# LayerNorm transformer layers: block-sparse linear, routed bias, attention, gated feed-forward

A Trainium2 kernel in raw Bass, and a series of changes to it. Each change is traced through the code, then its result is given.

The kernel keeps `x` (16 tiles of 128 tokens by 512) in SBUF and updates it through a block-sparse linear layer, a routed expert bias, attention and a feed-forward layer. Each stage opens an `nc.Block()` with one instruction stream per engine, and only counted semaphores order the streams. In the tile-by-tile stages, `skewed` staggers each compute engine's loop: a static prologue, a `Fori` with two tiles per trip, and a static tail, with most buffers held as two halves selected by tile parity. The matmuls of most stages split operands into a high and a low part and sum the three products in `PASSES`. Each `LayerNorm` runs its statistics on the vector engine and its power on GpSimd, and `consts`, raised once by the `affine_select` that fills `ident`, serves as its `ready` semaphore.

## The inputs

The reference program's inputs, by name, type and shape:

~~~text
L0_attn_data: float32 [8, 256, 512]
L0_attn_mask: int32 [512, 512]
L0_attn_weight: float32 [512, 512]
L0_attn_bias: float32 [512]
L0_ffn_router_weight: float32 [64, 512]
L0_ffn_router_bias: float32 [64]
L0_ffn_expert_bias: float32 [64, 512]
L1_attn_Wq: float32 [4096, 512]
L1_attn_Wk_down: float32 [256, 512]
L1_attn_Wv_down: float32 [256, 512]
L1_attn_Wk_up: float32 [1024, 256]
L1_attn_Wv_up: float32 [1024, 256]
L1_attn_Wo: float32 [512, 4096]
L1_ffn_gate_w: float32 [1376, 512]
L1_ffn_up_w: float32 [1376, 512]
L1_ffn_down_w: float32 [512, 1376]
L1_ffn_gate_scale: float32 []
L1_ffn_up_scale: float32 []
L1_ffn_down_scale: float32 []
~~~

## The kernel

This version passes the check below. Parts that the changes do not touch are left out, as marked.

~~~python
from contextlib import ExitStack
import concourse.bass as bass
from concourse import mybir
F32 = mybir.dt.float32
F32R = mybir.dt.float32r
I32 = mybir.dt.int32
ALU = mybir.AluOpType
ACT = mybir.ActivationFunctionType
AX_X = mybir.AxisListType.X
P = 128
HID = 512
KC = HID // P
BATCH, SEQ = 8, 256
TOKENS = BATCH * SEQ
TILES = TOKENS // P
EXPERTS = 64
BLOCK = 32
EPS = 1e-5
KV_HEADS = 8
GROUP = 4
HEAD = 128
LATENT = 32
PAIRS = BATCH // 2
PAIR = 2 * SEQ
SCALE = float(HEAD) ** -0.5
MASKED = -1.0e30
INTER = 1376
CHUNKS = -(-INTER // P)
GROUPS = TILES // 4
HI, LO = 0, 1
PASSES = ((HI, HI), (LO, HI), (HI, LO))
def known(t):
    return isinstance(t, int)
def skewed(eng, depth, body):
    first = depth + depth % 2 + 2
    for i in range(first):
        body(i, i % 2, lambda k, i=i: i - k >= 0)
    with eng.Fori(first // 2, TILES // 2) as j:
        for par in range(2):
            body(2 * j + par, par, lambda k: True)
    for i in range(TILES, TILES + depth):
        body(i, i % 2, lambda k, i=i: i - k < TILES)
class LayerNorm:
    def __init__(self, sb, sem, name, half, ready):
        self.bn = sb(f"bn_{name}", [P, 2, 6])
        self.mv = sb(f"mv_{name}", [P, 2, 2])
        self.mean = sb(f"mean_{name}", [P, TILES])
        self.ve = sb(f"ve_{name}", [P, TILES])
        self.rstd = sb(f"rstd_{name}", [P, TILES])
        self.half = half
        self.ready = ready
        self.bn_done = sem(f"bn_done_{name}")
        self.mv_done = sem(f"mv_done_{name}")
        self.ve_done = sem(f"ve_done_{name}")
        self.rstd_done = sem(f"rstd_done_{name}")
    def stats(self, dve, src, t, par):
        dve.bn_stats(self.bn[:, par, :], src).then_inc(self.bn_done, 1)
    def aggregate(self, dve, t, par):
        wait_alone(dve, self.bn_done, t + 1, self.ready)
        dve.bn_aggr(self.mv[:, par, :], self.bn[:, par, :]).then_inc(self.mv_done, 1)
    def variance(self, dve, t, par):
        dve.wait_ge(self.mv_done, t + 1)
        dve.tensor_copy(self.mean[:, bass.ds(t, 1)], self.mv[:, par, 0:1])
        dve.tensor_scalar(self.ve[:, bass.ds(t, 1)], self.mv[:, par, 1:2], EPS, None, ALU.add).then_inc(self.ve_done, 1)
    def power(self, pool, t):
        pool.wait_ge(self.ve_done, t + 1)
        pool.tensor_tensor(self.rstd[:, bass.ds(t, 1)], self.ve[:, bass.ds(t, 1)], self.half, ALU.pow).then_inc(self.rstd_done, 1)
    def apply(self, dve, out, src, t):
        dve.wait_ge(self.ve_done, t + 1)
        dve.wait_ge(self.rstd_done, t + 1)
        return dve.tensor_scalar(out, src, self.mean[:, bass.ds(t, 1)], self.rstd[:, bass.ds(t, 1)], ALU.subtract, ALU.mult)
def wait_alone(eng, done, value, ready):
    if not known(value):
        eng.lower_val(value)
    eng.wait_ge(ready, 1)
    eng.wait_ge(done, value)
def hi_part(act, parts, src):
    return act.activation(parts[HI], src, ACT.Copy)
def lo_part(dve, parts, src):
    return dve.tensor_tensor(parts[LO], src, parts[HI].bitcast(F32), ALU.subtract)
def build(nc, x_in, mask_t, w0_t, bias0, router_t, router_bias, expert_bias, kv_down_t, k_up_t, v_up_t,
          wq_g, wo_g, gate_c, up_c, down_c, scales, out):
    whole = ExitStack()
    def sem(name):
        return whole.enter_context(nc.semaphore(name))
    def sb(name, shape, dt=F32, stack=whole):
        return stack.enter_context(nc.sbuf_tensor(name, shape, dt))
    def ps(name, shape, stack):
        return stack.enter_context(nc.psum_tensor(name, shape, F32))
    def split(name, shape, stack=whole):
        return [sb(name + "_hi", shape, F32R, stack), sb(name + "_lo", shape, F32R, stack)]
    k_scr = nc.dram_tensor("k_scratch", [KV_HEADS, 2, P, TOKENS], F32, kind="Internal").ap()
    v_scr = nc.dram_tensor("v_scratch", [KV_HEADS, PAIRS, 2, P, 4, HEAD], F32, kind="Internal").ap()
    with whole:
        x = sb("x", [P, TILES, HID])
        ident = sb("ident", [P, P])
        half = sb("half", [P, 1])
        consts = sem("consts")
        ln = [LayerNorm(sb, sem, f"ln{n}", half[:, 0:1], consts) for n in range(4)]
        block_sparse_linear(nc, sem, sb, ps, split, x, ident, half, consts, ln[0], x_in, mask_t, w0_t, bias0)
        routed_bias(nc, sem, sb, ps, split, x, ident, ln[1], router_t, router_bias, expert_bias)
        with ExitStack() as held:
            h3 = split("h3", [P, KC, TOKENS], held)
            normalize_for_attention(nc, sem, sb, ps, x, ident, ln[2], h3)
            keys_and_values(nc, sem, sb, ps, split, ident, h3, kv_down_t, k_up_t, v_up_t, k_scr, v_scr)
            attention(nc, sem, sb, ps, split, x, ident, h3, wq_g, wo_g, k_scr, v_scr)
        feed_forward(nc, sem, sb, ps, split, x, ident, ln[3], gate_c, up_c, down_c, scales, out)
def block_sparse_linear(nc, sem, sb, ps, split, x, ident, half, consts, ln, x_in, mask_t, w0_t, bias0):
    with ExitStack() as st:
        mask = sb("mask", [P, KC, HID], I32, st)
        w_raw = sb("w0_raw", [P, KC, HID], F32, st)
        w0 = split("w0", [P, KC, HID], st)
        bias = sb("bias0", [P, HID], F32, st)
# ... lines 114 to 118 left out
        ps_t = ps("a_ps_t", [P, 2, HID], st)
        ps_y = ps("a_ps_y", [P, 2, HID], st)
        ps_b = ps("a_ps_b", [P, HID], st)
        x_loaded = [sem(f"a_x_loaded{n}") for n in range(2)]
        mask_loaded, w_loaded, bias_loaded = sem("a_mask_loaded"), sem("a_w_loaded"), sem("a_bias_loaded")
        block_zeroed = sem("a_block_zeroed")
        zeroed, const_done = sem("a_zeroed"), sem("a_const_done")
        rows_done, blocks_done, on_done, masked = sem("a_rows_done"), sem("a_blocks_done"), sem("a_on_done"), sem("a_masked")
        w_hi_done, w_lo_done = sem("a_w_hi_done"), sem("a_w_lo_done")
        h_done, t_done, hi_done, lo_done = sem("a_h_done"), sem("a_t_done"), sem("a_hi_done"), sem("a_lo_done")
        y_done, xb_done, x_done = sem("a_y_done"), sem("a_xb_done"), sem("a_x_done")
        with nc.Block() as block:
            @block.sync
            def _(sp):
                def load(t, par):
                    if not known(t) or t >= 2:
                        sp.wait_ge(x_loaded[par], 8 * (t - par))
                    sp.dma_start(x[:, bass.ds(t, 1), :], x_in[bass.ds(t * P, P), :].rearrange("(a p) f -> p a f", a=1)).then_inc(x_loaded[par], 16)
                load(0, 0)
                load(1, 1)
                with sp.Fori(1, TILES // 2) as j:
                    load(2 * j, 0)
                    load(2 * j + 1, 1)
            @block.scalar
            def _(act):
                act.dma_start(mask[:, :, :], mask_t.rearrange("(c p) n -> p c n", p=P)).then_inc(mask_loaded, 16)
                act.dma_start(w_raw[:, :, :], w0_t.rearrange("(c p) n -> p c n", p=P)).then_inc(w_loaded, 16)
                act.dma_start(bias[:, :], bias0.partition_broadcast(P)).then_inc(bias_loaded, 16)
                act.wait_ge(masked, 1)
                hi_part(act, [w[:, :, :] for w in w0], w_raw[:, :, :]).then_inc(w_hi_done, 1)
                def body(i, par, live):
                    if live(1):
                        t, pt = i - 1, (par - 1) % 2
                        act.wait_ge(t_done, t + 1)
                        if not known(t) or t >= 2:
                            act.wait_ge(y_done, t - 1)
                        hi_part(act, [p[:, :, :] for p in ht[pt]], ps_t[:, pt, :].rearrange("p (c n) -> p c n", c=KC)).then_inc(hi_done, 1)
                skewed(act, 1, body)
            @block.gpsimd
            def _(pool):
                pool.memset(half[:, :], -0.5).then_inc(zeroed, 1)
                pool.memset(ident[:, :], 0.0).then_inc(zeroed, 1)
                pool.wait_ge(zeroed, 2)
                pool.affine_select(out=ident[:, :], in_=ident[:, :], compare_op=ALU.not_equal, fill=1.0, base=0,
                                   pattern=[[-1, P]], channel_multiplier=1).then_inc(consts, 1)
                pool.wait_ge(consts, 1)
                pool.wait_ge(bias_loaded, 16)
                def body(i, par, live):
                    if live(0):
                        ln.power(pool, i)
                    if live(1):
                        t = i - 1
                        pool.wait_ge(h_done, t + 1)
                        pool.tensor_tensor(x[:, bass.ds(t, 1), :].rearrange("p a f -> p (a f)"), x[:, bass.ds(t, 1), :].rearrange("p a f -> p (a f)"), bias[:, :], ALU.add).then_inc(xb_done, 1)
                skewed(pool, 1, body)
            @block.vector
            def _(dve):
                dve.memset(same_block[:, :], 0.0).then_inc(block_zeroed, 1)
                dve.wait_ge(block_zeroed, 1)
                for q in range(0, P, BLOCK):
                    last = dve.memset(same_block[q:q + BLOCK, q:q + BLOCK], 1.0)
                last.then_inc(const_done, 1)
                dve.wait_ge(mask_loaded, 16)
                dve.tensor_reduce(row_sums[:, :], mask[:, :, :].rearrange("p c (n b) -> p (c n) b", b=BLOCK), AX_X, ALU.add).then_inc(rows_done, 1)
                dve.wait_ge(blocks_done, 1)
                dve.tensor_scalar(block_on[:, :], ps_b[:, 0:KC * HID // BLOCK], 0.0, None, ALU.is_gt).then_inc(on_done, 1)
                dve.wait_ge(w_loaded, 16)
                dve.wait_ge(on_done, 1)
                w_blocks = w_raw[:, :, :].rearrange("p c (n b) -> p (c n) b", b=BLOCK)
                dve.tensor_tensor(w_blocks, w_blocks, block_on[:, :].unsqueeze(2).to_broadcast([P, KC * HID // BLOCK, BLOCK]), ALU.mult).then_inc(masked, 1)
                dve.wait_ge(w_hi_done, 1)
                lo_part(dve, [w[:, :, :] for w in w0], w_raw[:, :, :]).then_inc(w_lo_done, 1)
                def body(i, par, live):
                    if live(3):
                        t, pt = i - 3, (par - 3) % 2
                        dve.wait_ge(y_done, t + 1)
                        dve.wait_ge(xb_done, t + 1)
                        xt = x[:, bass.ds(t, 1), :].rearrange("p a f -> p (a f)")
                        dve.tensor_tensor(xt, ps_y[:, pt, :], xt, ALU.add).then_inc(x_done, 1)
                    if live(0):
                        dve.wait_ge(x_loaded[par], 8 * (i - par) + 16)
                        ln.stats(dve, x[:, bass.ds(i, 1), :], i, par)
                    if live(2):
                        t, pt = i - 2, par
                        dve.wait_ge(hi_done, t + 1)
                        lo_part(dve, [p[:, :, :] for p in ht[pt]], ps_t[:, pt, :].rearrange("p (c n) -> p c n", c=KC)).then_inc(lo_done, 1)
                    if live(0):
                        ln.aggregate(dve, i, par)
                    if live(1):
                        t, pt = i - 1, (par - 1) % 2
                        if not known(t) or t >= 2:
                            dve.wait_ge(t_done, t - 1)
                        ln.apply(dve, h[:, pt, :], x[:, bass.ds(t, 1), :].rearrange("p a f -> p (a f)"), t).then_inc(h_done, 1)
                    if live(0):
                        ln.variance(dve, i, par)
                skewed(dve, 3, body)
            @block.tensor
            def _(pe):
                pe.wait_ge(rows_done, 1)
                pe.wait_ge(const_done, 1)
                pe.matmul(ps_b[:, 0:KC * HID // BLOCK], same_block[:, :], row_sums[:, :], start=True, stop=True).then_inc(blocks_done, 1)
                pe.wait_ge(w_lo_done, 1)
                pe.wait_ge(consts, 1)
                def body(i, par, live):
                    if live(2):
                        t, pt = i - 2, par
                        pe.wait_ge(lo_done, t + 1)
                        if not known(t) or t >= 2:
                            pe.wait_ge(x_done, t - 1)
                        for c in range(KC):
                            for n, (a, b) in enumerate(PASSES):
                                last = pe.matmul(ps_y[:, pt, :], ht[pt][a][:, c, :], w0[b][:, c, :],
                                                 start=(c == 0 and n == 0), stop=(c == KC - 1 and n == 2))
                        last.then_inc(y_done, 1)
                    if live(1):
                        t, pt = i - 1, (par - 1) % 2
                        pe.wait_ge(h_done, t + 1)
                        if not known(t) or t >= 2:
                            pe.wait_ge(lo_done, t - 1)
                        for c in range(KC):
                            last = pe.transpose(ps_t[:, pt, c * P:(c + 1) * P], h[:, pt, c * P:(c + 1) * P], ident[:, :])
                        last.then_inc(t_done, 1)
                skewed(pe, 2, body)
def routed_bias(nc, sem, sb, ps, split, x, ident, ln, router_t, router_bias, expert_bias):
    with ExitStack() as st:
        router = sb("router", [P, KC, EXPERTS], F32, st)
        r_bias = sb("r_bias", [P, EXPERTS], F32, st)
        e_bias = sb("e_bias", [P, HID], F32, st)
        h = sb("h1", [P, 2, HID], F32, st)
# ... lines 248 to 270 left out
        with nc.Block() as block:
            @block.sync
            def _(sp):
                sp.dma_start(router[:, :, :], router_t.rearrange("(c p) n -> p c n", p=P)).then_inc(loaded, 16)
                sp.dma_start(r_bias[:, :], router_bias.partition_broadcast(P)).then_inc(loaded, 16)
                sp.dma_start(e_bias[0:EXPERTS, :], expert_bias).then_inc(loaded, 16)
            @block.gpsimd
            def _(pool):
                pool.memset(e_bias[EXPERTS:P, :], 0.0).then_inc(zeroed, 1)
                pool.wait_ge(zeroed, 1)
                pool.memset(chosen[:, :, EXPERTS:P], 0.0).then_inc(zeroed, 1)
                def body(i, par, live):
                    if live(0):
                        ln.power(pool, i)
                skewed(pool, 0, body)
            @block.scalar
            def _(act):
                def body(i, par, live):
                    if live(3):
                        t, pt = i - 3, (par - 3) % 2
                        act.wait_ge(ct_done, t + 1)
                        if not known(t) or t >= 2:
                            act.wait_ge(mix_done, t - 1)
                        act.activation(chosen_t[:, pt, :], ps_c[:, pt, 0:P], ACT.Copy).then_inc(ctc_done, 1)
                    if live(1):
                        t, pt = i - 1, (par - 1) % 2
                        act.wait_ge(t_done, t + 1)
                        if not known(t) or t >= 2:
                            act.wait_ge(l_done, t - 1)
                        act.activation(ht[:, pt, :], ps_t[:, pt, :], ACT.Copy).then_inc(ht_done, 1)
                    if live(2):
                        t, pt = i - 2, par
                        act.wait_ge(max_done, t + 1)
                        if not known(t) or t >= 2:
                            act.wait_ge(chosen_done, t - 1)
                        act.activation(e[:, pt, :], logits[:, pt, :], ACT.Exp, bias=neg_max[:, pt:pt + 1],
                                       accum_out=total[:, pt:pt + 1]).then_inc(exp_done, 1)
                skewed(act, 3, body)
            @block.vector
            def _(dve):
                dve.wait_ge(loaded, 48)
                dve.wait_ge(zeroed, 2)
                def body(i, par, live):
                    tile = lambda t: x[:, bass.ds(t, 1), :].rearrange("p a f -> p (a f)")
                    if live(5):
                        t5, p5 = i - 5, (par - 5) % 2
                        if not known(t5) or t5 >= 1:
                            dve.wait_ge(u_done, t5)
                        ln.apply(dve, hh[:, :], tile(t5), t5).then_inc(hh_done, 1)
                    if live(3):
                        t3, p3 = i - 3, (par - 3) % 2
                        wait_alone(dve, exp_done, t3 + 1, ln.ready)
                        dve.max(top[:, p3, :], e[:, p3, :]).then_inc(top_done, 1)
                    if live(5):
                        dve.wait_ge(hh_done, t5 + 1)
                        dve.wait_ge(mix_done, t5 + 1)
                        if not known(t5) or t5 >= 1:
                            dve.wait_ge(x_done, t5)
                        dve.wait_ge(inv_done, t5 + 1)
                        dve.scalar_tensor_tensor(mix[:, :], hh[:, :], top_sum[:, bass.ds(t5, 1)], ps_m[:, p5, :], ALU.mult, ALU.add).then_inc(u_done, 1)
                    if live(3):
                        wait_alone(dve, top_done, t3 + 1, ln.ready)
                        dve.match_replace(rest[:, p3, :], top[:, p3, :], e[:, p3, :], 0.0).then_inc(rest_done, 1)
                    if live(5):
                        dve.wait_ge(u_done, t5 + 1)
                        dve.scalar_tensor_tensor(tile(t5), mix[:, :], inv_total[:, bass.ds(t5, 1)], tile(t5), ALU.mult, ALU.add).then_inc(x_done, 1)
                    if live(0):
                        ln.stats(dve, x[:, bass.ds(i, 1), :], i, par)
                    if live(3):
                        dve.reduce_sum(top_sum[:, bass.ds(t3, 1)], top[:, p3, :], AX_X)
                        dve.reciprocal(inv_total[:, bass.ds(t3, 1)], total[:, p3:p3 + 1]).then_inc(inv_done, 1)
                        dve.wait_ge(rest_done, t3 + 1)
                        if not known(t3) or t3 >= 2:
                            dve.wait_ge(ct_done, t3 - 1)
                        dve.tensor_tensor(chosen[:, p3, 0:EXPERTS], e[:, p3, :], rest[:, p3, :], ALU.subtract).then_inc(chosen_done, 1)
                    if live(0):
                        ln.aggregate(dve, i, par)
                    if live(2):
                        t, pt = i - 2, par
                        dve.wait_ge(l_done, t + 1)
                        if not known(t) or t >= 2:
                            dve.wait_ge(exp_done, t - 1)
                        dve.tensor_tensor(logits[:, pt, :], ps_l[:, pt, 0:EXPERTS], r_bias[:, :], ALU.add).then_inc(lb_done, 1)
                    if live(1):
                        t, pt1 = i - 1, (par - 1) % 2
                        if not known(t) or t >= 2:
                            dve.wait_ge(t_done, t - 1)
                        ln.apply(dve, h[:, pt1, :], tile(t), t).then_inc(h_done, 1)
                    if live(2):
                        t, pt = i - 2, par
                        dve.wait_ge(lb_done, t + 1)
                        dve.tensor_reduce(neg_max[:, pt:pt + 1], logits[:, pt, :], AX_X, ALU.max, negate=True).then_inc(max_done, 1)
                    if live(0):
                        ln.variance(dve, i, par)
                skewed(dve, 5, body)
            @block.tensor
            def _(pe):
                pe.wait_ge(loaded, 48)
                pe.wait_ge(zeroed, 2)
                def body(i, par, live):
                    if live(4):
                        t, pt = i - 4, par
                        pe.wait_ge(ctc_done, t + 1)
                        if not known(t) or t >= 2:
                            pe.wait_ge(u_done, t - 1)
                        pe.matmul(ps_m[:, pt, :], chosen_t[:, pt, :], e_bias[:, :], start=True, stop=True).then_inc(mix_done, 1)
                    if live(2):
                        t, pt = i - 2, par
                        pe.wait_ge(ht_done, t + 1)
                        if not known(t) or t >= 2:
                            pe.wait_ge(lb_done, t - 1)
                        for c in range(KC):
                            last = pe.matmul(ps_l[:, pt, 0:EXPERTS], ht[:, pt, c * P:(c + 1) * P], router[:, c, :],
                                             start=(c == 0), stop=(c == KC - 1))
                        last.then_inc(l_done, 1)
                    if live(3):
                        t, pt = i - 3, (par - 3) % 2
                        pe.wait_ge(chosen_done, t + 1)
                        if not known(t) or t >= 2:
                            pe.wait_ge(ctc_done, t - 1)
                        pe.transpose(ps_c[:, pt, 0:P], chosen[:, pt, :], ident[:, :]).then_inc(ct_done, 1)
                    if live(1):
                        t, pt = i - 1, (par - 1) % 2
                        pe.wait_ge(h_done, t + 1)
                        if not known(t) or t >= 2:
                            pe.wait_ge(ht_done, t - 1)
                        for c in range(KC):
                            last = pe.transpose(ps_t[:, pt, c * P:(c + 1) * P], h[:, pt, c * P:(c + 1) * P], ident[:, :])
                        last.then_inc(t_done, 1)
                skewed(pe, 4, body)
def normalize_for_attention(nc, sem, sb, ps, x, ident, ln, h3):
    with ExitStack() as st:
        h = sb("h2", [P, 2, HID], F32, st)
        ps_t = ps("c_ps_t", [P, 2, HID], st)
        h_done, t_done, hi_done, lo_done = sem("c_h_done"), sem("c_t_done"), sem("c_hi_done"), sem("c_lo_done")
        def transposed(pt):
            return ps_t[:, pt, :].rearrange("p (c n) -> p c n", c=KC)
        with nc.Block() as block:
            @block.gpsimd
            def _(pool):
                def body(i, par, live):
                    if live(0):
                        ln.power(pool, i)
                skewed(pool, 0, body)
            @block.scalar
            def _(act):
                def body(i, par, live):
                    if live(1):
                        t, pt = i - 1, (par - 1) % 2
                        act.wait_ge(t_done, t + 1)
                        hi_part(act, [p[:, :, bass.ds(t * P, P)] for p in h3], transposed(pt)).then_inc(hi_done, 1)
                skewed(act, 1, body)
            @block.vector
            def _(dve):
                def body(i, par, live):
                    if live(0):
                        ln.stats(dve, x[:, bass.ds(i, 1), :], i, par)
                    if live(2):
                        t, pt = i - 2, par
                        dve.wait_ge(hi_done, t + 1)
                        lo_part(dve, [p[:, :, bass.ds(t * P, P)] for p in h3], transposed(pt)).then_inc(lo_done, 1)
                    if live(0):
                        ln.aggregate(dve, i, par)
                    if live(1):
                        t, pt = i - 1, (par - 1) % 2
                        if not known(t) or t >= 2:
                            dve.wait_ge(t_done, t - 1)
                        ln.apply(dve, h[:, pt, :], x[:, bass.ds(t, 1), :].rearrange("p a f -> p (a f)"), t).then_inc(h_done, 1)
                    if live(0):
                        ln.variance(dve, i, par)
                skewed(dve, 2, body)
            @block.tensor
            def _(pe):
                def body(i, par, live):
                    if live(1):
                        t, pt = i - 1, (par - 1) % 2
                        pe.wait_ge(h_done, t + 1)
                        if not known(t) or t >= 2:
                            pe.wait_ge(lo_done, t - 1)
                        for c in range(KC):
                            last = pe.transpose(ps_t[:, pt, c * P:(c + 1) * P], h[:, pt, c * P:(c + 1) * P], ident[:, :])
                        last.then_inc(t_done, 1)
                skewed(pe, 1, body)
def kv_tasks():
# ... lines 455 to 462 left out
def keys_and_values(nc, sem, sb, ps, split, ident, h3, kv_down_t, k_up_t, v_up_t, k_scr, v_scr):
    SPAN = 4 * SEQ
    BANKS, STAGES = 8, 4
# ... lines 466 to 473 left out
    with ExitStack() as st:
# ... lines 475 to 495 left out
        def freed(eng, n):
            before = n - BANKS
            if before >= 0:
                if before in down_count:
                    eng.wait_ge(z_done, down_count[before])
                else:
                    eng.wait_ge(lo_done, lo_count[before])
        def outlet(n):
            kind, quad, a, b = tasks[n]
# ... lines 505 to 509 left out
        with nc.Block() as block:
            @block.sync
            def _(sp):
                for n, (src, _) in enumerate(pieces):
                    if n >= 2:
                        sp.wait_ge(w_lo_done, n - 1)
                    sp.dma_start(raw[:, n % 2, :], src).then_inc(raw_loaded[n % 2], 16)
                for k, n in enumerate(stage_order):
                    kind, quad, a, b = tasks[n]
                    sp.wait_ge(lo_done, lo_count[n])
                    if k >= STAGES:
                        sp.wait_ge(stored[k % STAGES], 32 * (k // STAGES))
                    for part in (HI, LO):
                        src = stage[k % STAGES][part][:, :].bitcast(F32)
                        if kind == "K":
                            pair = 2 * quad + a
                            sp.dma_start(k_scr[b, part, :, pair * PAIR:(pair + 1) * PAIR], src).then_inc(stored[k % STAGES], 16)
                        else:
                            pair = 2 * quad + a // 4
                            sp.dma_start(v_scr[4 * b:4 * b + 4, pair, part, :, a % 4, :].rearrange("g p d -> p g d"),
                                         src.rearrange("p (g d) -> p g d", g=4)).then_inc(stored[k % STAGES], 16)
                for k in range(STAGES):
                    sp.wait_ge(stored[k], 32 * (len(stage_order) // STAGES))
            @block.scalar
            def _(act):
                for n, (_, parts) in enumerate(pieces):
                    act.wait_ge(raw_loaded[n % 2], 16 * (n // 2 + 1))
                    hi_part(act, parts, raw[:, n % 2, :]).then_inc(w_hi_done, 1)
                for n, (kind, quad, a, b) in enumerate(tasks):
                    act.wait_ge(task_done, n + 1)
                    if kind == "Z":
                        before = [at[("C", q, jp, 1)] for q, jp in [(quad, a // 2 - 2) if a >= 4 else (quad - 1, a // 2 + 2)] if q >= 0]
                        if before:
                            act.wait_ge(task_done, before[0] + 1)
                        act.activation(z[:, a // 2 % 2, :, a % 2, :].rearrange("p h (t l) -> p h t l", t=2),
                                       bank[:, n % BANKS, :].rearrange("p (t h l) -> p h t l", t=2, h=KV_HEADS), ACT.Copy).then_inc(z_done, 1)
                    else:
                        if kind == "C" and quad == 1:
                            act.wait_ge(task_done, at[("K", 0, 1, KV_HEADS - 1) if a < 2 else ("V", 0, 7, 1)] + 1)
                        k = stage_count.get(n, 0)
                        if k >= STAGES:
                            act.wait_ge(stored[k % STAGES], 32 * (k // STAGES))
                        parts, src = outlet(n)
                        hi_part(act, parts, src).then_inc(hi_done, 1)
            @block.vector
            def _(dve):
                for n, (_, parts) in enumerate(pieces):
                    dve.wait_ge(w_hi_done, n + 1)
                    lo_part(dve, parts, raw[:, n % 2, :]).then_inc(w_lo_done, 1)
                for k, n in enumerate(hi_order):
                    dve.wait_ge(hi_done, k + 1)
                    parts, src = outlet(n)
                    lo_part(dve, parts, src).then_inc(lo_done, 1)
# ... lines 563 to 597 left out
def attention(nc, sem, sb, ps, split, x, ident, h3, wq_g, wo_g, k_scr, v_scr):
    HEADS = 2 * GROUP
    with ExitStack() as st:
# ... lines 601 to 627 left out
        UNITS = PAIRS * KV_HEADS
        LAST = KV_HEADS - 1
        def groups(eng, group):
            group(0, True, False)
            with eng.Fori(1, LAST) as g:
                group(g, False, False)
            group(LAST, False, True)
        with nc.Block() as block:
            @block.sync
            def _(sp):
                def load_raw(src, sets):
                    if not known(sets) or sets >= 1:
                        sp.wait_ge(w_lo, 4 * sets)
                    sp.dma_start(raw[:, :, :], src).then_inc(raw_loaded, 16)
                def group(g, first, last):
                    for p in range(PAIRS):
                        u = PAIRS * g + p
                        if not (first and p == 0):
                            sp.wait_ge(s_done, HEADS * u)
                        for part in (HI, LO):
                            sp.dma_start(k[part][:, :].bitcast(F32), k_scr[bass.ds(g, 1), part, :, p * PAIR:(p + 1) * PAIR].rearrange("a p n -> p (a n)")).then_inc(k_loaded, 16)
                        if not (first and p == 0):
                            sp.wait_ge(pv_done, 4 * u)
                        for part in (HI, LO):
                            sp.dma_start(v[part][:, :, :].bitcast(F32), v_scr[bass.ds(g, 1), p, part, :, :, :].rearrange("a p t d -> p (a t) d")).then_inc(v_loaded, 16)
                        if p == 0:
                            load_raw(wo_g[bass.ds(g, 1), :, :, :].rearrange("a p h n -> p (a h) n"), 2 * g + 1)
                        if p == 1 and not last:
                            load_raw(wq_g[bass.ds(g + 1, 1), :, :, :].rearrange("a p c n -> p (a c) n"), 2 * g + 2)
                load_raw(wq_g[0, :, :, :], 0)
                groups(sp, group)
            @block.gpsimd
            def _(pool):
                pool.memset(causal[:, :], 0.0).then_inc(mask_zero, 1)
                pool.wait_ge(mask_zero, 1)
                pool.affine_select(out=causal[:, P:2 * P], in_=causal[:, P:2 * P], compare_op=ALU.is_ge, fill=MASKED, base=0,
                                   pattern=[[-1, P]], channel_multiplier=1).then_inc(mask_done, 1)
                def group(g, first, last):
                    for p in range(PAIRS):
                        for b in range(2):
                            for h in range(GROUP):
                                wait_alone(pool, inv_done, HEADS * (PAIRS * g + p) + GROUP * b + h + 1, mask_done)
                                pool.tensor_scalar(prob[:, b, h, 0:P], prob[:, b, h, 0:P], inv_sum[:, b, h, 0:1], 1.0, ALU.mult, ALU.mult)
                                pool.tensor_scalar(prob[:, b, h, P:3 * P], prob[:, b, h, P:3 * P], inv_sum[:, b, h, 1:2], 1.0,
                                                   ALU.mult, ALU.mult).then_inc(normed, 1)
                groups(pool, group)
# ... lines 674 to 907 left out
def feed_forward(nc, sem, sb, ps, split, x, ident, ln, gate_c, up_c, down_c, scales, out):
    with ExitStack() as st:
# ... lines 910 to 927 left out
        LAST = GROUPS - 1
        weights = (gate, up, down)
        FLIP = 2 * CHUNKS
        def groups(eng, group):
            group(0, True, False)
            with eng.Fori(1, LAST) as g:
                group(g, False, False)
            group(LAST, False, True)
# ... lines 936 to 939 left out
        with nc.Block() as block:
            @block.sync
            def _(sp):
                sp.dma_start(scale[:, :], scales.partition_broadcast(P)).then_inc(scale_loaded, 16)
                for c in range(CHUNKS):
                    for n, src in enumerate((gate_c, up_c, down_c)):
                        if c:
                            sp.wait_ge(w_lo, 3 * (c - 1) + n + 1)
                        sp.dma_start(raw[n][:, :], src[c, :, :]).then_inc(raw_loaded[n], 16)
                def group(g, first, last):
                    for tt in range(4):
                        t = 4 * g + tt
                        sp.wait_ge(x_done, t + 1)
                        sp.dma_start(out[bass.ds(t * P, P), :].rearrange("(a p) f -> p a f", a=1), x[:, bass.ds(t, 1), :]).then_inc(stored, 16)
                groups(sp, group)
                sp.wait_ge(stored, 16 * TILES)
            @block.gpsimd
            def _(pool):
                def group(g, first, last):
                    for tt in range(4):
                        ln.power(pool, 4 * g + tt)
                groups(pool, group)
            @block.scalar
            def _(act):
                def flipped(g):
                    for tt in range(4):
                        act.wait_ge(t_done, 4 * g + tt + 1)
                        ring = tt if known(g) and g == 0 else (FLIP + tt) % 4
                        hi_part(act, [w[:, :, tt * P:(tt + 1) * P] for w in ht], ps_r[:, ring, :].rearrange("p (c n) -> p c n", c=KC)).then_inc(h_hi, 1)
                def weight_hi(c):
                    for n, w in enumerate(weights):
                        act.wait_ge(raw_loaded[n], 16 * (c + 1))
                        hi_part(act, piece(w, c), raw[n][:, :]).then_inc(w_hi, 1)
                def group(g, first, last):
                    for c in range(CHUNKS):
                        at = CHUNKS * g + c
                        if first and c + 1 < CHUNKS:
                            weight_hi(c + 1)
                        act.wait_ge(gate_done, at + 1)
                        if not (first and c == 0):
                            act.wait_ge(inner_lo, at)
                        act.activation(act_buf[:, :], ps_r[:, 2 * c % 4, :], ACT.Silu, scale=scale[:, 0:1]).then_inc(silu_done, 1)
                        act.wait_ge(prod_done, at + 1)
                        if c >= 2:
                            act.wait_ge(down_used, (CHUNKS - 1) * g + c - 1)
                        elif not first:
                            act.wait_ge(y_done, 4 * g)
                        hi_part(act, [w[:, :] for w in inner[c % 2]], act_buf[:, :]).then_inc(inner_hi, 1)
                    if not last:
                        flipped(g + 1)
                act.wait_ge(scale_loaded, 16)
                weight_hi(0)
                flipped(0)
                groups(act, group)
            @block.vector
            def _(dve):
                def normalize(g, tt):
# ... lines 997 to 1002 left out
                    if not known(g) or g >= 1:
                        dve.wait_ge(t_done, 4 * (g - 1) + tt + 1)
                    ln.apply(dve, h[:, tt, :], tile, t).then_inc(h_done, 1)
                def flipped(g):
                    for tt in range(4):
# ... lines 1008 to 1014 left out
                def group(g, first, last):
                    for c in range(CHUNKS):
# ... lines 1017 to 1023 left out
                        dve.scalar_tensor_tensor(act_buf[:, :], ps_r[:, (2 * c + 1) % 4, :], scale[:, 1:2], act_buf[:, :],
                                                 ALU.mult, ALU.mult).then_inc(prod_done, 1)
                        dve.wait_ge(inner_hi, at + 1)
                        lo_part(dve, [w[:, :] for w in inner[c % 2]], act_buf[:, :]).then_inc(inner_lo, 1)
                    if not last:
                        flipped(g + 1)
                    for tt in range(4):
                        t = 4 * g + tt
                        dve.wait_ge(y_done, t + 1)
                        tile = x[:, bass.ds(t, 1), :].rearrange("p a f -> p (a f)")
                        dve.scalar_tensor_tensor(tile, ps_y[:, tt, :], scale[:, 2:3], tile, ALU.mult, ALU.add).then_inc(x_done, 1)
                dve.wait_ge(scale_loaded, 16)
                for tt in range(4):
# ... lines 1037 to 1041 left out
            def _(pe):
                def flip(g):
                    for tt in range(4):
                        pe.wait_ge(h_done, 4 * g + tt + 1)
                        ring = tt if known(g) and g == 0 else (FLIP + tt) % 4
                        if not known(g) or g >= 1:
                            pe.wait_ge((silu_done, prod_done)[tt % 2], CHUNKS * g - (1 if tt < 2 else 0))
                        for c in range(KC):
                            last = pe.transpose(ps_r[:, ring, c * P:(c + 1) * P], h[:, tt, c * P:(c + 1) * P], ident[:, :])
                        last.then_inc(t_done, 1)
                def project(w, c, bank, done):
                    for k in range(KC):
# ... lines 1054 to 1056 left out
                def multiply_down(g, c, first):
# ... lines 1058 to 1060 left out
                    for tt in range(4):
                        if c == 0 and not first:
                            pe.wait_ge(x_done, 4 * (g - 1) + tt + 1)
                        for n, (a, b) in enumerate(PASSES):
                            last = pe.matmul(ps_y[:, tt, :], inner[c % 2][a][:, tt * P:(tt + 1) * P], down[b][:, c, :],
# ... lines 1066 to 1081 left out
                            multiply_down(g, c - 1, first)
                    if not last:
                        flip(g + 1)
                    multiply_down(g, CHUNKS - 1, first)
                flip(0)
                groups(pe, group)
def lay_out(inputs):
    import numpy as np
    def a(name):
        return np.asarray(inputs[name])
    def rows(w, n):
        return np.ascontiguousarray(w.T.reshape(-1, P, n, w.shape[0] // n).transpose(2, 1, 0, 3))
    def padded(w):
        return np.concatenate([w, np.zeros((CHUNKS * P - INTER, w.shape[1]), w.dtype)], axis=0)
# ... lines 1096 to 1109 left out
        "in_up_c": rows(padded(a("L1_ffn_up_w")), CHUNKS).reshape(CHUNKS, P, HID),
        "in_down_c": padded(a("L1_ffn_down_w").T).reshape(CHUNKS, P, HID),
        "in_scales": np.stack([a("L1_ffn_gate_scale"), a("L1_ffn_up_scale"), a("L1_ffn_down_scale")]),
    }
    return {name: np.ascontiguousarray(v) for name, v in arrays.items()}
def kernel(**inputs):
    import concourse.bacc as bacc
    from concourse.bass_utils import run_bass_kernel_spmd
    nc = bacc.Bacc("TRN2", target_bir_lowering=False, num_devices=1)
    arrays = lay_out(inputs)
    args = [nc.dram_tensor(name, a.shape, mybir.dt.from_np(a.dtype), kind="ExternalInput").ap() for name, a in arrays.items()]
    out = nc.dram_tensor("out", (TOKENS, HID), F32, kind="ExternalOutput").ap()
    build(nc, *args, out)
    result = run_bass_kernel_spmd(nc, [arrays], core_ids=[0])
    return result.results[0]["out"].reshape(BATCH, SEQ, HID)
~~~

## The check

Each version is built for the chip and then run in the instruction-level simulator with its race detector on. The run must end, and the outputs must be finite and agree with the reference within bounds. A version can fail by a data race (a PSUM bank conflict among them), a semaphore race, a deadlock, NaN or inf, wrong values, a read of memory that it has not written, or a refusal by the build. The simulator fills memory that was never written with NaN and refuses most reads of bytes that still belong to an earlier tile.

## Change 1, to the kernel above

~~~diff
--- before.py
+++ after.py
@@ -217,7 +217,6 @@
                 pe.wait_ge(rows_done, 1)
                 pe.wait_ge(const_done, 1)
                 pe.matmul(ps_b[:, 0:KC * HID // BLOCK], same_block[:, :], row_sums[:, :], start=True, stop=True).then_inc(blocks_done, 1)
-                pe.wait_ge(w_lo_done, 1)
                 pe.wait_ge(consts, 1)
                 def body(i, par, live):
                     if live(2):
~~~

The change removes the tensor engine's `wait_ge(w_lo_done, 1)` that stood between the `ps_b` matmul and the tile loop of `block_sparse_linear`. Two things are to be checked: whether the wait on `lo_done` before the first `ps_y` matmul also orders the vector engine's earlier write of the low half of `w0`, and whether the scalar engine's write of the high half of `w0` is ordered before that matmul.

In the vector queue `lo_part` on `w0` comes ahead of the tile loop, and tile 0's `lo_part` on `ht` comes in iteration 2 of it. Between them run `bn_stats`, `bn_aggr`, the variance pair and `ln.apply` for tile 0, with waits on `bn_done`, `mv_done` and `rstd_done`. The Trainium skill's page "PSUM — Partial Sum Buffer" states that the VectorE queue is strict FIFO and that an attached increment fires on completion. Its page "VectorE: DVE Perf Modes" states that one intervening VectorE op removes the stale read behind a write. `lo_done` at 1 therefore implies that the low half has landed, and `pe.wait_ge(lo_done, t + 1)` with t = 0 precedes the first `ps_y` matmul.

The high half is written by `hi_part` on the scalar engine, which increments `w_hi_done`. The vector engine runs `dve.wait_ge(w_hi_done, 1)` before the low-half subtraction, so the path is `w_hi_done`, the subtraction, tile 0's `lo_part`, `lo_done`, the matmul.

The transposes ahead of that matmul read only `h` and `ident`, which `h_done` and `consts` hold.

Verdict: it passes the check.

Result: the version passed the check.

## Change 2, to the kernel above

~~~diff
--- before.py
+++ after.py
@@ -319,7 +319,7 @@
                         ln.apply(dve, hh[:, :], tile(t5), t5).then_inc(hh_done, 1)
                     if live(3):
                         t3, p3 = i - 3, (par - 3) % 2
-                        wait_alone(dve, exp_done, t3 + 1, ln.ready)
+                        dve.wait_ge(exp_done, t3 + 1)
                         dve.max(top[:, p3, :], e[:, p3, :]).then_inc(top_done, 1)
                     if live(5):
                         dve.wait_ge(hh_done, t5 + 1)
@@ -327,9 +327,9 @@
                         if not known(t5) or t5 >= 1:
                             dve.wait_ge(x_done, t5)
                         dve.wait_ge(inv_done, t5 + 1)
-                        dve.scalar_tensor_tensor(mix[:, :], hh[:, :], top_sum[:, bass.ds(t5, 1)], ps_m[:, p5, :], ALU.mult, ALU.add).then_inc(u_done, 1)
+                        dve.scalar_tensor_tensor(mix[:, :], hh[:, :], top_sum[:, p5:p5 + 1], ps_m[:, p5, :], ALU.mult, ALU.add).then_inc(u_done, 1)
                     if live(3):
-                        wait_alone(dve, top_done, t3 + 1, ln.ready)
+                        dve.wait_ge(top_done, t3 + 1)
                         dve.match_replace(rest[:, p3, :], top[:, p3, :], e[:, p3, :], 0.0).then_inc(rest_done, 1)
                     if live(5):
                         dve.wait_ge(u_done, t5 + 1)
~~~

The change replaces two `wait_alone` calls in the vector loop of `routed_bias` with plain waits, and makes the `mix` instruction read `top_sum` at column `p5`. Two things are to be checked: whether the plain waits on `exp_done` and `top_done` hold `dve.max` and `dve.match_replace` until their inputs are complete, and whether column `p5` of `top_sum` holds the sum for tile `t5` when it is read.

The scalar engine's `ACT.Exp` activation writes `e[:, pt, :]` and adds 1 to `exp_done` for each tile, and `dve.max` adds 1 to `top_done`. The plain waits keep the same thresholds, `t3 + 1`, directly ahead of `dve.max` and `dve.match_replace`. What is dropped is `eng.lower_val(value)`, which the other plain waits of this loop do without, and `eng.wait_ge(ready, 1)`, where `ready` is `consts`. It reached 1 in `block_sparse_linear`, whose tensor loop could not start without it, and nothing printed lowers it. Both inputs are still complete when read.

`reduce_sum` writes `top_sum[:, bass.ds(t3, 1)]`, one column per tile, columns 0 to 15. The `mix` instruction now reads column `p5 = (par - 5) % 2`, which is t5 % 2, so it only ever reads column 0 or 1. Those columns are written once each, for tiles 0 and 1, and never again.

Tiles 0 and 1 come out right. Every tile from 2 to 15 multiplies `hh` by the sum of tile 0 or tile 1, then by its own `inv_total[:, bass.ds(t5, 1)]`. Those columns were written earlier in the same queue, and `dve.wait_ge(inv_done, t5 + 1)` ahead of the `mix` instruction covers those writes, so nothing races and the values are finite. For 14 of 16 tiles the normalized rows enter `x` with another tile's routing weights, and the output is wrong.

Verdict: it gives wrong values.

Result: the version gave wrong values.

~~~text
output 0 (8, 256, 512): relative error 6.046e-02 (under 2e-2 is asked for); farthest at (1, 190, 325): -10.365090370178223 for 48.23952865600586
~~~

## Change 3, to the kernel above

~~~diff
--- before.py
+++ after.py
@@ -222,6 +222,16 @@
                 def body(i, par, live):
                     if live(2):
                         t, pt = i - 2, par
+                        pe.wait_ge(h_done, t + 1)
+                        if not known(t) or t >= 2:
+                            pe.wait_ge(lo_done, t - 1)
+                        for c in range(KC):
+                            last = pe.transpose(ps_t[:, pt, c * P:(c + 1) * P], h[:, pt, c * P:(c + 1) * P], ident[:, :])
+                        last.then_inc(t_done, 1)
+                    if live(3):
+                        t, pt = i - 3, (par - 3) % 2
+                        if known(t) and t == 0:
+                            pe.wait_ge(w_lo_done, 1)
                         pe.wait_ge(lo_done, t + 1)
                         if not known(t) or t >= 2:
                             pe.wait_ge(x_done, t - 1)
@@ -230,15 +240,7 @@
                                 last = pe.matmul(ps_y[:, pt, :], ht[pt][a][:, c, :], w0[b][:, c, :],
                                                  start=(c == 0 and n == 0), stop=(c == KC - 1 and n == 2))
                         last.then_inc(y_done, 1)
-                    if live(1):
-                        t, pt = i - 1, (par - 1) % 2
-                        pe.wait_ge(h_done, t + 1)
-                        if not known(t) or t >= 2:
-                            pe.wait_ge(lo_done, t - 1)
-                        for c in range(KC):
-                            last = pe.transpose(ps_t[:, pt, c * P:(c + 1) * P], h[:, pt, c * P:(c + 1) * P], ident[:, :])
-                        last.then_inc(t_done, 1)
-                skewed(pe, 2, body)
+                skewed(pe, 3, body)
 def routed_bias(nc, sem, sb, ps, split, x, ident, ln, router_t, router_bias, expert_bias):
     with ExitStack() as st:
         router = sb("router", [P, KC, EXPERTS], F32, st)
~~~

The change delays the tensor engine's transposes and `ps_y` matmuls in `block_sparse_linear` by one iteration each, puts the transposes first, and adds a `w_lo_done` wait for tile 0. Two things are to be checked: whether the new order lets every wait on `h_done`, `lo_done`, `x_done` and `y_done` be met, and whether the buffer indices `pt` still select the halves of `ps_t`, `ht` and `ps_y` belonging to tile `t`.

`skewed(pe, 3, body)` gives iterations 0 to 5, then 6 to 15 in the `Fori`, then 16 to 18, so all 16 tiles pass both steps once. The tensor queue runs transposes 0, transposes 1, matmuls 0, transposes 2, matmuls 1 and so on. Transposes t+1 need `h_done` at t+2, from `ln.apply` in vector iteration t+2. Ahead of that stand the `x` update of tile t-1, needing `y_done` at t, and `lo_part` of tile t, which through `hi_done` needs transposes t and matmuls t-2. All of those precede transposes t+1 in the tensor queue. Matmuls t need `lo_done` at t+1, from that `lo_part`, and `x_done` at t-1, from vector iteration t+1. `w_lo_done` is raised before the vector loop. No wait closes a circle.

Transposes take t = i-2 with `pt = par`, matmuls t = i-3 with `(par - 3) % 2`; both equal t % 2. Each half returns after two tiles: counts of t-1 on `lo_done`, `x_done`, `y_done` and `t_done` free `ps_t`, `ps_y`, `ht` and `h` respectively.

Verdict: it passes the check.

Result: the version passed the check.

## Change 4, on top of change 3

~~~diff
--- before.py
+++ after.py
@@ -44,15 +44,16 @@
     def __init__(self, sb, sem, name, half, ready):
         self.bn = sb(f"bn_{name}", [P, 2, 6])
         self.mv = sb(f"mv_{name}", [P, 2, 2])
-        self.mean = sb(f"mean_{name}", [P, TILES])
+        self.neg_mean = sb(f"neg_mean_{name}", [P, TILES])
         self.ve = sb(f"ve_{name}", [P, TILES])
-        self.rstd = sb(f"rstd_{name}", [P, TILES])
+        self.factors = sb(f"factors_{name}", [P, TILES, 2])
         self.half = half
         self.ready = ready
         self.bn_done = sem(f"bn_done_{name}")
         self.mv_done = sem(f"mv_done_{name}")
         self.ve_done = sem(f"ve_done_{name}")
         self.rstd_done = sem(f"rstd_done_{name}")
+        self.shift_done = sem(f"shift_done_{name}")
     def stats(self, dve, src, t, par):
         dve.bn_stats(self.bn[:, par, :], src).then_inc(self.bn_done, 1)
     def aggregate(self, dve, t, par):
@@ -60,20 +61,28 @@
         dve.bn_aggr(self.mv[:, par, :], self.bn[:, par, :]).then_inc(self.mv_done, 1)
     def variance(self, dve, t, par):
         dve.wait_ge(self.mv_done, t + 1)
-        dve.tensor_copy(self.mean[:, bass.ds(t, 1)], self.mv[:, par, 0:1])
+        dve.tensor_scalar(self.neg_mean[:, bass.ds(t, 1)], self.mv[:, par, 0:1], -1.0, None, ALU.mult)
         dve.tensor_scalar(self.ve[:, bass.ds(t, 1)], self.mv[:, par, 1:2], EPS, None, ALU.add).then_inc(self.ve_done, 1)
     def power(self, pool, t):
         pool.wait_ge(self.ve_done, t + 1)
-        pool.tensor_tensor(self.rstd[:, bass.ds(t, 1)], self.ve[:, bass.ds(t, 1)], self.half, ALU.pow).then_inc(self.rstd_done, 1)
+        pool.tensor_tensor(self.factor(t, 0), self.ve[:, bass.ds(t, 1)], self.half, ALU.pow).then_inc(self.rstd_done, 1)
+        pool.wait_ge(self.rstd_done, t + 1)
+        pool.tensor_tensor(self.factor(t, 1), self.neg_mean[:, bass.ds(t, 1)], self.factor(t, 0), ALU.mult).then_inc(self.shift_done, 1)
+    def factor(self, t, n):
+        return self.factors[:, bass.ds(t, 1), n:n + 1].rearrange("p t n -> p (t n)")
     def apply(self, dve, out, src, t):
-        dve.wait_ge(self.ve_done, t + 1)
-        dve.wait_ge(self.rstd_done, t + 1)
-        return dve.tensor_scalar(out, src, self.mean[:, bass.ds(t, 1)], self.rstd[:, bass.ds(t, 1)], ALU.subtract, ALU.mult)
+        dve.wait_ge(self.shift_done, t + 1)
+        return dve.tensor_scalar(out, src, self.factor(t, 0), self.factor(t, 1), ALU.mult, ALU.add)
+    def activate(self, act, out, src, t):
+        act.wait_ge(self.shift_done, t + 1)
+        return act.activation(out, src, ACT.Identity, bias=self.factor(t, 1), scale=self.factor(t, 0))
 def wait_alone(eng, done, value, ready):
     if not known(value):
         eng.lower_val(value)
     eng.wait_ge(ready, 1)
     eng.wait_ge(done, value)
+def tile_of(x, t):
+    return x[:, bass.ds(t, 1), :].rearrange("p a f -> p (a f)")
 def hi_part(act, parts, src):
     return act.activation(parts[HI], src, ACT.Copy)
 def lo_part(dve, parts, src):
@@ -164,13 +173,13 @@
                 pool.wait_ge(consts, 1)
                 pool.wait_ge(bias_loaded, 16)
                 def body(i, par, live):
+                    if live(2):
+                        t = i - 2
+                        pool.wait_ge(h_done, t + 1)
+                        pool.tensor_tensor(tile_of(x, t), tile_of(x, t), bias[:, :], ALU.add).then_inc(xb_done, 1)
                     if live(0):
                         ln.power(pool, i)
-                    if live(1):
-                        t = i - 1
-                        pool.wait_ge(h_done, t + 1)
-                        pool.tensor_tensor(x[:, bass.ds(t, 1), :].rearrange("p a f -> p (a f)"), x[:, bass.ds(t, 1), :].rearrange("p a f -> p (a f)"), bias[:, :], ALU.add).then_inc(xb_done, 1)
-                skewed(pool, 1, body)
+                skewed(pool, 2, body)
             @block.vector
             def _(dve):
                 dve.memset(same_block[:, :], 0.0).then_inc(block_zeroed, 1)
@@ -189,12 +198,11 @@
                 dve.wait_ge(w_hi_done, 1)
                 lo_part(dve, [w[:, :, :] for w in w0], w_raw[:, :, :]).then_inc(w_lo_done, 1)
                 def body(i, par, live):
-                    if live(3):
-                        t, pt = i - 3, (par - 3) % 2
+                    if live(4):
+                        t, pt = i - 4, par
                         dve.wait_ge(y_done, t + 1)
                         dve.wait_ge(xb_done, t + 1)
-                        xt = x[:, bass.ds(t, 1), :].rearrange("p a f -> p (a f)")
-                        dve.tensor_tensor(xt, ps_y[:, pt, :], xt, ALU.add).then_inc(x_done, 1)
+                        dve.tensor_tensor(tile_of(x, t), ps_y[:, pt, :], tile_of(x, t), ALU.add).then_inc(x_done, 1)
                     if live(0):
                         dve.wait_ge(x_loaded[par], 8 * (i - par) + 16)
                         ln.stats(dve, x[:, bass.ds(i, 1), :], i, par)
@@ -204,20 +212,13 @@
                         lo_part(dve, [p[:, :, :] for p in ht[pt]], ps_t[:, pt, :].rearrange("p (c n) -> p c n", c=KC)).then_inc(lo_done, 1)
                     if live(0):
                         ln.aggregate(dve, i, par)
-                    if live(1):
-                        t, pt = i - 1, (par - 1) % 2
-                        if not known(t) or t >= 2:
-                            dve.wait_ge(t_done, t - 1)
-                        ln.apply(dve, h[:, pt, :], x[:, bass.ds(t, 1), :].rearrange("p a f -> p (a f)"), t).then_inc(h_done, 1)
-                    if live(0):
                         ln.variance(dve, i, par)
-                skewed(dve, 3, body)
+                skewed(dve, 4, body)
             @block.tensor
             def _(pe):
                 pe.wait_ge(rows_done, 1)
                 pe.wait_ge(const_done, 1)
                 pe.matmul(ps_b[:, 0:KC * HID // BLOCK], same_block[:, :], row_sums[:, :], start=True, stop=True).then_inc(blocks_done, 1)
-                pe.wait_ge(w_lo_done, 1)
                 pe.wait_ge(consts, 1)
                 def body(i, par, live):
                     if live(2):
~~~

The change makes `LayerNorm` compute a scale and shift in `factors`, adds `activate`, takes `apply` out of the vector loop of `block_sparse_linear`, re-staggers two of its loops and drops a `w_lo_done` wait. Two things are to be checked: whether `shift_done` orders both columns of `factors` before every reader, and whether some engine still writes `h` and increments `h_done` for each tile in `block_sparse_linear`.

In `power` the first `tensor_tensor` writes `factor(t, 0)` and raises `rstd_done`. `pool.wait_ge(self.rstd_done, t + 1)` holds the second, which writes `factor(t, 1)` and raises `shift_done`. `apply` and `activate` both wait for `shift_done` at `t + 1`, so both columns are complete before any reader.

In the version it starts from, `block_sparse_linear` wrote `h` with one instruction, `ln.apply(dve, h[:, pt, :], ...).then_inc(h_done, 1)`, in the vector loop. The diff deletes it. `activate` is defined but no line calls it, and the scalar loop still holds only `hi_part`. Nothing writes `h`, and `h_done` stays 0.

The tensor engine stops at transposes of tile 0 on `pe.wait_ge(h_done, t + 1)`, needing 1. `t_done` stays 0, so the scalar engine stops before tile 0's `hi_part`. `hi_done` stays 0, so the vector engine stops in iteration 2 at tile 0's `lo_part`. GpSimd finishes `power` for tiles 0 and 1, then stops in iteration 2 on `pool.wait_ge(h_done, t + 1)`. All four wait, directly or through `t_done` and `hi_done`, on `h_done`, which no instruction raises. The dropped `w_lo_done` wait plays no part; the wait for tile 0 inside the loop remains.

Verdict: it deadlocks.

Result: the version deadlocked.

~~~text
DeadlockException: Deadlock detected!
simulate(): machine quiescent with 30 timeline(s) still parked — deadlock:
  core 0 I-103: parked on SemWait { wait: SyncWait { sync_type: semaphore, id: 136, ant_name: Some("a_t_done"), wait_mode: sem_ge_imm, wait_value: Some(1), wait_reg: None }, receive_overhead_ns: 8 }
  core 0 I-105: parked on DeviceAcquire { device: Engine { engine: Activation, component: WAIT_STAGE }, role: OTHER, parts: DeviceParts { mask: 65535, mode: 0 } }
  core 0 I-107: parked on DeviceAcquire { device: Engine { engine: Activation, component: WAIT_STAGE }, role: OTHER, parts: DeviceParts { mask: 65535, mode: 0 } }
  core 0 I-152: parked on SemWait { wait: SyncWait { sync_type: semaphore, id: 135, ant_name: Some("a_h_done"), wait_mode: sem_ge_imm, wait_value: Some(1), wait_reg: None }, receive_overhead_ns: 35 }
[cut]
~~~
